# A change to a kernel

A Trainium2 kernel in raw Bass. Each change is traced through the code before it is run; then its result is given, and at the end why.

## The inputs

From the reference program:

~~~python
kernel_name = 'mk_gps_d1_gnn_r16_8e442d'
~~~

The reference program's inputs, by name, type and shape:

~~~text
x: float32 [3125, 256]
src: int32 [50000]
dst: int32 [50000]
edge_type_3: int32 [50000]
L0_gnn_conv_w: float32 [3, 3, 256, 256]
L0_gnn_gru_wih: float32 [3, 768, 256]
L0_gnn_gru_whh: float32 [3, 768, 256]
L0_gnn_gru_bih: float32 [3, 768]
L0_gnn_gru_bhh: float32 [3, 768]
L0_gnn_ln_gamma: float32 [256]
L0_gnn_ln_beta: float32 [256]
L0_mix_Wqkv: float32 [768, 256]
L0_mix_bqkv: float32 [768]
L0_mix_Wproj: float32 [256, 256]
L0_mix_bproj: float32 [256]
L0_mix_temperature: float32 [1, 8, 1, 1]
L0_ffn_Wg: float32 [256, 8]
L0_ffn_bg: float32 [8]
L0_ffn_W1: float32 [8, 256, 1024]
L0_ffn_b1: float32 [8, 1024]
L0_ffn_W2: float32 [8, 1024, 256]
L0_ffn_b2: float32 [8, 256]
~~~

## The kernel

This version passes the check below. Parts that the changes do not touch are left out, as marked.

~~~python
import concourse.bass as bass
from concourse import mybir
from contextlib import ExitStack
F32 = mybir.dt.float32
F16 = mybir.dt.float16
BF16 = mybir.dt.bfloat16
I16 = mybir.dt.int16
I32 = mybir.dt.int32
ALU = mybir.AluOpType
ACT = mybir.ActivationFunctionType
AX = mybir.AxisListType
N, C, E = 3125, 256, 50000
STEPS, TYPES = 3, 3
P = 128
KC = C // P
PT = 112
TILES = 28
NP = PT * TILES
GW = 4 * PT
GROUPS = NP // GW
LAST = N - PT * (TILES - 1)
# ... lines 22 to 32 left out
NB = (EROWS + BATCH) // BATCH
FIRST = NCH - NB * BATCH
SLABS = 9
# ... lines 36 to 39 left out
HEADS, HD = 8, 32
ND = HD // 2 + 1
FEAT = ND * HD + HD + 1
FCH = (FEAT + P - 1) // P
FP = FCH * P
VD = HD + 1
SC = float(HD) ** 0.25
XPT, HID = 8, 1024
HC = HID // P
ST = 2 * P
SLOTS = (2 * NP // ST + XPT) * ST
def counted(eng, sem, base):
    count = [0]
    def step(ins):
        count[0] += 1
        ins.then_inc(sem, 1)
        eng.wait_ge(sem, base + count[0])
        return count[0]
    return step
def scoped(nc, ctx):
    mine = []
    def sem(name):
        mine.append(nc.alloc_semaphore(name))
        return mine[-1]
# ... lines 64 to 68 left out
def gps_layer_kernel(nc, A):
    def sb(name, shape, dt=F32):
        return nc.alloc_sbuf_tensor(name, shape, dt)
    sem = nc.alloc_semaphore
# ... lines 73 to 77 left out
    sums = nc.dram_tensor("h_sums", [NP, C], F32).ap()
# ... lines 79 to 82 left out
    ident = sb("ident", [P, P])
# ... lines 84 to 94 left out
    with nc.Block() as block:
        @block.gpsimd
        def _(e):
            e.memset(ident[:, :], 0.0).then_inc(s_z, 1)
            e.wait_ge(s_z, 1)
            e.affine_select(out=ident[:, :], in_=ident[:, :], compare_op=ALU.not_equal, fill=1.0,
                            base=0, pattern=[[-1, P]], channel_multiplier=1).then_inc(s_c, 1)
            e.memset(ones[:, :], 1.0).then_inc(s_c, 1)
            e.iota(iota_d[:, :], [[1, DT]], base=0, channel_multiplier=0).then_inc(s_c, 1)
# ... lines 104 to 110 left out
    with nc.sbuf_tensor("acc_mix", [PT, TILES, C], F32) as acc:
        with nc.sbuf_tensor("xnT", [P, KC, NP], F32) as xnT:
# ... lines 113 to 116 left out
    with nc.sbuf_tensor("acc", [PT, TILES, C], F32) as acc:
        gnn_out(nc, A, acc, acc_rows, sums)
        ffn(nc, A, acc, ident, ones, slots_in, slots_out, out)
def edge_tables(nc, A, ones, keys, bases, idx0, idx1, tab):
    with ExitStack() as ctx:
        sem = scoped(nc, ctx)
        def sb(name, shape, dt=F32):
            return ctx.enter_context(nc.sbuf_tensor(name, shape, dt))
        def ps(name, shape):
            return ctx.enter_context(nc.psum_tensor(name, shape, F32))
# ... lines 127 to 133 left out
        low, high, span = (sb(f"e_{n}", [1, NB]) for n in ("low", "high", "span"))
# ... lines 135 to 141 left out
        e_set, e_in, e_io, e_d, e_row, e_t, e_lim, e_pl, e_low, e_pb = (sem(f"edge_{n}") for n in (
            "set", "loaded", "iota", "dve", "rows", "turned", "limits", "limits_turned", "lows", "lows_spread"))
        with nc.Block() as block:
# ... lines 145 to 155 left out
            def _(e):
                e.memset(anti[:, :], 0.0).then_inc(e_io, 1)
                e.wait_ge(e_io, 1)
                e.affine_select(out=anti[:, :], in_=anti[:, :], compare_op=ALU.not_equal, fill=1.0,
                                base=1 - P, pattern=[[1, P]], channel_multiplier=1).then_inc(e_io, 1)
            @block.vector
            def _(e):
# ... lines 163 to 172 left out
                e.scalar_tensor_tensor(out=rows[:, 1, :, :], in0=ef[:, 2, :, :], scalar=float(NP), in1=ef[:, 0, :, :], op0=ALU.mult, op1=ALU.add).then_inc(e_row, 1)
# ... lines 174 to 177 left out
                e.tensor_reduce(lim[:, 1, :], target[:, :, :], AX.X, ALU.max).then_inc(e_lim, 1)
                step(e.tensor_scalar(ef[:, 1, :, :], inside[:, :, :], -float(2 * NODST), float(2 * NODST), ALU.mult, ALU.add))
                step(e.tensor_tensor(target[:, :, :], target[:, :, :], ef[:, 1, :, :], ALU.add))
                e.tensor_reduce(lim[:, 0, :], target[:, :, :], AX.X, ALU.min).then_inc(e_lim, 1)
# ... lines 182 to 188 left out
                e.tensor_copy(low3[:, :].rearrange("a (b c) -> a b c", c=BATCH), low[:, :].unsqueeze(2).to_broadcast([1, NB, BATCH])).then_inc(e_low, 1)
# ... lines 190 to 223 left out
def normalise(nc, tag, acc, xnT, ident, load=None, rows=None, cols=None, keep=None):
    with ExitStack() as ctx:
        sem = scoped(nc, ctx)
# ... lines 227 to 231 left out
        xr = ctx.enter_context(nc.sbuf_tensor(f"{tag}_xr", [PT, 2, C], F32))
        pt = [ctx.enter_context(nc.psum_tensor(f"{tag}_pt{i}", [P, KC, 256], F32)) for i in range(2)]
        n_z, n_in, n_d, n_v, n_s, n_x, n_t, n_c, n_o, n_g, n_l, n_b = (sem(f"norm_{tag}_{n}") for n in (
            "zeroed", "loaded", "dve", "var", "std", "rows", "turned", "copied", "stored", "high", "low", "stats"))
        with nc.Block() as block:
            @block.vector
            def _(e):
# ... lines 239 to 241 left out
                with e.Fori(0, TILES) as i:
                    e.bn_stats(stats[:, bass.ds(i, 1), :].rearrange("p a c -> p (a c)"), acc[:, bass.ds(i, 1), :].rearrange("p a c -> p (a c)")).then_inc(n_b, 1)
# ... lines 244 to 252 left out
                with e.Fori(0, TILES // 2) as pair:
                    i = pair * 2
                    for b in range(2):
# ... lines 256 to 258 left out
                        e.tensor_scalar(xr[:, b, :], acc[:, bass.ds(i + b, 1), :].rearrange("p a c -> p (a c)"),
                                        mv[:, bass.ds(i + b, 1), 0], rstd[:, bass.ds(i + b, 1)],
                                        ALU.subtract, ALU.mult).then_inc(n_x, 1)
                        if rows is not None:
                            e.wait_ge(n_g, i + b + 1)
                            e.tensor_tensor(gm[:, bass.ds(i + b, 1), C:2 * C].rearrange("p a c -> p (a c)"), xr[:, b, :],
                                            gm[:, bass.ds(i + b, 1), 0:C].rearrange("p a c -> p (a c)"), ALU.subtract).then_inc(n_l, 1)
            @block.scalar
            def _(e):
                e.wait_ge(n_v, 1)
                e.activation(std[:, :], rstd[:, :], ACT.Sqrt).then_inc(n_s, 1)
                if keep is not None:
                    e.sem_inc(n_g, 2)
                with e.Fori(0, TILES // 2) as pair:
                    i = pair * 2
                    for b in range(2):
                        e.wait_ge(n_x, i + b + 1)
                        if rows is not None:
                            e.activation(gm[:, bass.ds(i + b, 1), 0:C].rearrange("p a c -> p (a c)"), xr[:, b, :], ACT.Copy).then_inc(n_g, 1)
                        if keep is not None:
                            e.activation(keep[:, bass.ds(i + b, 1), :].rearrange("p a c -> p (a c)"), xr[:, b, :], ACT.Copy).then_inc(n_g, 1)
                        e.wait_ge(n_t, i + b + 3)
                        e.activation(xnT[:, :, bass.ds((i + b) * PT, PT)], pt[b][:, :, 0:PT], ACT.Copy).then_inc(n_c, 1)
            @block.tensor
            def _(e):
                e.sem_inc(n_c, 2)
                e.sem_inc(n_t, 2)
                with e.Fori(0, TILES // 2) as pair:
                    i = pair * 2
                    for b in range(2):
                        e.wait_ge(n_x, i + b + 1)
                        e.wait_ge(n_c, i + b + 1)
                        for k in range(KC):
                            last = e.transpose(pt[b][:, k, 0:PT], xr[:, b, k * P:(k + 1) * P], ident[0:PT, 0:PT])
                        last.then_inc(n_t, 1)
            @block.sync
            def _(e):
                if load is not None:
                    n = PT * (TILES - 1)
                    e.dma_start(acc[:, 0:TILES - 1, :], load[0:n, :].rearrange("(i p) c -> p i c", p=PT)).then_inc(n_in, 16)
                    e.wait_ge(n_z, 1)
                    e.dma_start(acc[0:LAST, TILES - 1, :], load[n:N, :]).then_inc(n_in, 16)
                    e.wait_ge(n_l, TILES)
                    e.dma_start(rows.rearrange("(i p) c -> p i c", p=PT), gm[:, :, :]).then_inc(n_o, 16)
                    e.wait_ge(n_c, TILES + 2)
                    e.dma_start(cols, xnT[:, :, :]).then_inc(n_o, 16)
                    e.wait_ge(n_o, 32)
def mix(nc, A, acc, xnT, ident, ones):
    with ExitStack() as ctx:
        m_parts = ctx.enter_context(nc.sbuf_tensor("moments", [P, HEADS * FCH, 3, VD], BF16))
        qT = [ctx.enter_context(nc.sbuf_tensor(f"q_cols{i}", [P, KC, NP], F16)) for i in range(2)]
        mix_moments(nc, A, xnT, ident, ones, m_parts, qT)
        yo = ctx.enter_context(nc.sbuf_tensor("mix_y", [PT, TILES, C], F32))
        mix_queries(nc, ident, m_parts, qT, yo)
        mix_project(nc, A, acc, ident, ones, yo)
def mix_moments(nc, A, xnT, ident, ones, m_parts, qT):
    with ExitStack() as ctx:
        sem = scoped(nc, ctx)
        def sb(name, shape, dt=F32):
            return ctx.enter_context(nc.sbuf_tensor(f"mk_{name}", shape, dt))
        def ps(name, shape):
            return ctx.enter_context(nc.psum_tensor(f"mk_{name}", shape, F32))
# ... lines 321 to 326 stand in the diff
        bkv = sb("bkv", [3, 2 * C])
        part = [sb(f"part{i}", [3, 2 * C], BF16) for i in range(3)]
# ... lines 329 to 358 stand in the diff
            a, b = column(h, 0), column(h, NW)
            cut = (a // 512 + 1) * 512
            return ((a, cut), (cut, b))
        with nc.Block() as block:
            @block.sync
            def _(e):
                e.dma_start(w[:, :, :], A["WqkvT"].rearrange("(k p) n -> p k n", p=P)).then_inc(S["in"], 16)
                e.dma_start(bq2[:, :], A["L0_mix_bqkv"][0:C].rearrange("(k p) -> k p", p=P)).then_inc(S["in"], 16)
                e.dma_start(bkv[:, :], A["L0_mix_bqkv"][C:3 * C].rearrange("(a n) -> a n", a=1).to_broadcast([3, 2 * C])).then_inc(S["in"], 16)
                e.dma_start(temp[:, :], A["L0_mix_temperature"].rearrange("a h b c -> (a b c) h").to_broadcast([P, HEADS])).then_inc(S["in"], 16)
            @block.gpsimd
# ... lines 370 to 412 stand in the diff
                    for h in range(0, HEADS, 2):
                        for half in range(2):
# ... lines 415 to 425 stand in the diff
                        h, c = (15 * m + j) // FCH, (15 * m + j) % FCH
                        r = 64 * (h % 2)
                        o = column(h, c * P)
                        mm = e.matmul(pm[m][:, j * VD:(j + 1) * VD], sums[:, o:o + P], ident[:, r:r + VD], start=(j == 0), stop=True, skip_group_check=True)
# ... lines 430 to 497 stand in the diff
                e.memset(sums[:, :], 0.0)
                e.memset(one[:, :, :], 1.0)
                e.memset(ones3[:, :], 1.0)
                for b in range(2):
                    e.memset(vf[b][:, :, 0:1], 1.0 / N)
                    e.memset(F[b][:, :, NF:NW], 1.0)
                e.wait_ge(S["in"], 16 * 4)
                step(e.tensor_copy(part[0][:, :], bkv[:, :]))
                step(e.tensor_tensor(left[:, :], bkv[:, :], part[0][:, :], ALU.subtract))
                step(e.tensor_copy(part[1][:, :], left[:, :]))
                step(e.tensor_tensor(left[:, :], left[:, :], part[1][:, :], ALU.subtract))
                step(e.tensor_copy(part[2][:, :], left[:, :]))
                step(e.tensor_scalar(three[:, :], part[0][:, :], ident[0:3, 0:1], None, ALU.mult))
                step(e.scalar_tensor_tensor(out=three[:, :], in0=part[1][:, :], scalar=ident[0:3, 1:2], in1=three[:, :], op0=ALU.mult, op1=ALU.add))
                step(e.scalar_tensor_tensor(out=bias3[:, :], in0=part[2][:, :], scalar=ident[0:3, 2:3], in1=three[:, :], op0=ALU.mult, op1=ALU.add))
                e.sem_inc(S["biased"], 1)
                step(e.tensor_tensor(tsq[:, :], temp[:, :], temp[:, :], ALU.mult))
                step(e.tensor_scalar(factor[:, :, :], tsq[:, :].unsqueeze(2).to_broadcast([P, HEADS, FCH]), 1.0 / 16, None, ALU.mult))
                for c in (0, FCH - 1):
                    step(e.tensor_scalar(factor[0:HD, :, c], factor[0:HD, :, c], 0.5, None, ALU.mult))
# ... lines 518 to 591 stand in the diff
                    step(e.tensor_copy(M[:, 15 * m:15 * m + n, :], pm[m][:, 0:n * VD].rearrange("p (u e) -> p u e", e=VD)))
                step(e.tensor_tensor(M[:, :, :], M[:, :, :], factor[:, :, :].rearrange("p h c -> p (h c)").unsqueeze(2).to_broadcast([P, HEADS * FCH, VD]), ALU.mult))
                step(e.tensor_copy(m_parts[:, :, 0, :], M[:, :, :]))
                step(e.tensor_tensor(M[:, :, :], M[:, :, :], m_parts[:, :, 0, :], ALU.subtract))
                step(e.tensor_copy(m_parts[:, :, 1, :], M[:, :, :]))
                step(e.tensor_tensor(m_parts[:, :, 2, :], M[:, :, :], m_parts[:, :, 1, :], ALU.subtract))
def mix_queries(nc, ident, m_parts, qT, yo):
    with ExitStack() as ctx:
        sem = scoped(nc, ctx)
        def sb(name, shape, dt=F32):
            return ctx.enter_context(nc.sbuf_tensor(f"mq_{name}", shape, dt))
        def ps(name, shape):
            return ctx.enter_context(nc.psum_tensor(f"mq_{name}", shape, F32))
        HPC = P // HD
        wrap = sb("wrap", [P, HPC, HD + HD // 2])
        sel = sb("sel", [P, HPC, FP], F16)
        rep = sb("rep", [P, HPC, P], F16)
        ones_row = sb("ones_row", [1, GW], F16)
        one_rows = sb("one_rows", [1, P], F16)
        a = [sb(f"a{b}", [P, GW]) for b in range(2)]
        F = [sb(f"F{c}", [P, GW]) for c in range(FCH)]
        zero = sb("zero", [1, P], F16)
        zero_y = sb("zero_y", [1, 4 * 3 * VD], F16)
        Fh = [[sb(f"Fh{b}{c}", [P, GW], F16) for c in range(FCH)] for b in range(2)]
        Fl = [[sb(f"Fl{b}{c}", [P, GW], F16) for c in range(FCH)] for b in range(2)]
        yr = sb("yr", [PT, 4, 1])
        ysum = sb("ysum", [PT, 4, VD])
        pa = ps("pa", [P, GW])
        pb = [ps(f"pb{c}", [P, GW]) for c in range(FCH)]
        py = [ps(f"py{b}", [PT, 4, 3, VD]) for b in range(2)]
        S = {n: sem(f"mq_{n}") for n in ("set", "ready", "a", "a_out", "b", "feat", "f_hi", "f_lo", "f_lo_pool", "y", "recip", "y_out")}
        TURNS = GROUPS * HEADS
        ON_POOL = (0, 1, 3)
        ON_DVE = [c for c in range(FCH) if c not in ON_POOL]
        def rows(c):
            return 2 * HD if c == FCH - 1 else P
        def turns(body, lead):
            def run(e):
                if lead:
                    lead(e, 0, 0)
                with e.Fori(0, TURNS // 2 - 1) as p:
# ... lines 633 to 637 left out
        with nc.Block() as block:
            @block.vector
            def _(e):
                step = counted(e, S["set"], 0)
                for hh in range(HPC):
                    step(e.tensor_copy(wrap[:, hh, 0:HD], ident[:, hh * HD:(hh + 1) * HD]))
                    step(e.tensor_copy(wrap[:, hh, HD:HD + HD // 2], ident[:, hh * HD:hh * HD + HD // 2]))
                step(e.memset(sel[:, :, :], 0.0))
                w4 = wrap[:, :, :].ap
                win = bass.AP(wrap[:, :, :].tensor, wrap[:, :, :].offset, [list(w4[0]), [HD + HD // 2, HPC], [1, ND], [1, HD]])
                for hh in range(HPC):
                    step(e.tensor_copy(sel[:, hh, 0:ND * HD].rearrange("p (d m) -> p d m", d=ND), win[:, hh, :, :]))
# ... lines 650 to 663 left out
                def low(e, w, b, c):
                    e.wait_ge(S["f_hi"], w * FCH + c + 1 + FCH)
                    e.wait_ge(S["y"], w + 1)
                    e.tensor_tensor(Fl[b][c][0:rows(c), :], F[c][0:rows(c), :], Fh[b][c][0:rows(c), :], ALU.subtract).then_inc(S["f_lo"], 1)
                def features(e, w, b):
                    e.wait_ge(S["a_out"], w + 2)
                    for c in range(FCH):
# ... lines 671 to 677 left out
                        e.tensor_tensor(F[c][0:rows(c), :], a[b][0:rows(c), :], pb[c][0:rows(c), :], ALU.mult).then_inc(S["feat"], 1)
# ... lines 679 to 682 left out
                def answer(e, w, b, more):
# ... lines 684 to 687 left out
                    e.tensor_reduce(ysum[:, :, :], py[b][:, :, :, :].rearrange("p t i e -> p t e i"), AX.X, ALU.add).then_inc(S["recip"], 1)
                    e.wait_ge(S["recip"], w * 2 + 1)
                    e.reciprocal(yr[:, :, :], ysum[:, :, 0:1]).then_inc(S["recip"], 1)
                    e.wait_ge(S["recip"], w * 2 + 2)
                    g, h = w // HEADS, w % HEADS
                    e.tensor_tensor(yo[:, bass.ds(g * 4, 4), bass.ds(h * HD, HD)], ysum[:, :, 1:VD],
                                    yr[:, :, :].to_broadcast([PT, 4, HD]), ALU.mult).then_inc(S["y_out"], 1)
                turns(answer, features)(e)
            @block.scalar
            def _(e):
                e.sem_inc(S["a_out"], 1)
                e.sem_inc(S["f_hi"], FCH)
                def high(e, w, b):
                    e.wait_ge(S["a"], w + 1)
                    e.wait_ge(S["feat"], w * FCH + 1)
                    e.activation(a[b][:, :], pa[:, :], ACT.Copy).then_inc(S["a_out"], 1)
                    for c in range(FCH):
                        e.wait_ge(S["feat"], w * FCH + c + 1 + FCH + 1)
                        e.wait_ge(S["y"], w + 1)
                        e.activation(Fh[b][c][0:rows(c), :], F[c][0:rows(c), :], ACT.Copy).then_inc(S["f_hi"], 1)
# ... lines 708 to 712 left out
            def _(e):
                e.sem_inc(S["f_lo_pool"], len(ON_POOL))
                def low(e, w, b):
                    for c in ON_POOL:
                        e.wait_ge(S["f_hi"], w * FCH + c + 1 + FCH)
                        e.wait_ge(S["y"], w + 1)
                        e.tensor_tensor(Fl[b][c][0:rows(c), :], F[c][0:rows(c), :], Fh[b][c][0:rows(c), :], ALU.subtract).then_inc(S["f_lo_pool"], 1)
# ... lines 720 to 724 left out
            def _(e):
# ... lines 726 to 730 left out
                def factor(e, w, bank, s, o, last_chunk):
                    g, h = w // HEADS, w % HEADS
                    for i in range(2):
                        mm = e.matmul(bank[:, :], s[:, bass.ds(h % HPC, 1), o:o + P].rearrange("p a c -> p (a c)"),
                                      qT[i][:, bass.ds(h // HPC, 1), bass.ds(g * GW, GW)].rearrange("p a c -> p (a c)"),
                                      start=(i == 0), stop=(i == 1 and not last_chunk))
                    if last_chunk:
                        mm = e.matmul(bank[:, :], one_rows[:, :], ones_row[:, :], start=False, stop=True)
# ... lines 739 to 742 left out
                def multiply(e, w, b, c):
# ... lines 744 to 752 left out
                    for t in range(4):
                        for f, parts in ((Fh, 3), (Fl, 2)):
                            mm = e.matmul(py[b][:, t, 0:parts, :].rearrange("p i e -> p (i e)"), f[b][c][:, t * PT:(t + 1) * PT],
# ... lines 756 to 762 left out
                def body(e, w, b, more):
                    if more:
                        vector(e, w + 1, 1 - b)
                    for c in range(FCH):
                        if more:
                            rotated(e, w + 1, 1 - b, c)
                        mm = multiply(e, w, b, c)
                    mm.then_inc(S["y"], 1)
                turns(body, lead)(e)
def mix_project(nc, A, acc, ident, ones, yo):
    with ExitStack() as ctx:
        sem = scoped(nc, ctx)
        def sb(name, shape, dt=F32):
            return ctx.enter_context(nc.sbuf_tensor(f"mp_{name}", shape, dt))
        def ps(name, shape):
            return ctx.enter_context(nc.psum_tensor(f"mp_{name}", shape, F32))
# ... lines 779 to 784 left out
        S = {n: sem(f"mp_{n}") for n in ("in", "ys", "turned", "yT", "sum", "added")}
# ... lines 786 to 794 left out
        with nc.Block() as block:
# ... lines 796 to 800 left out
            def _(e):
                def turn(e, i, b):
                    e.wait_ge(S["turned"], i + 1)
                    e.activation(ys[b][:, :], yo[:, bass.ds(i, 1), :].rearrange("p a c -> p (a c)"), ACT.Copy).then_inc(S["ys"], 1)
                def body(e, i, b, more):
                    if more:
                        turn(e, i + 1, 1 - b)
                    e.wait_ge(S["turned"], i + 3)
                    e.wait_ge(S["sum"], i + 1)
                    e.activation(yT[b][:, :, :], pt[b][:, :, :], ACT.Copy).then_inc(S["yT"], 1)
# ... lines 811 to 813 left out
            def _(e):
                e.sem_inc(S["turned"], 2)
                e.sem_inc(S["sum"], 2)
                e.wait_ge(S["in"], 32)
                def turn(e, i, b):
                    e.wait_ge(S["ys"], i + 1)
                    e.wait_ge(S["yT"], i + 1)
                    for k in range(KC):
                        mm = e.transpose(pt[b][:, k, :], ys[b][:, k * P:(k + 1) * P], ident[0:PT, 0:PT])
# ... lines 823 to 842 left out
def gnn_weights(nc, A, products, acc, acc_rows):
    with ExitStack() as ctx:
        sem = scoped(nc, ctx)
        wm = ctx.enter_context(nc.sbuf_tensor("gw_wm", [P, TYPES, STEPS, KC, C], F32))
        wi = ctx.enter_context(nc.sbuf_tensor("gw_wi", [P, TYPES, KC, 3 * C], F32))
        wc = [ctx.enter_context(nc.sbuf_tensor(f"gw_wc{s}", [P, TYPES, KC, 3 * C], F32)) for s in range(STEPS)]
        pw = [ctx.enter_context(nc.psum_tensor(f"gw_pw{i}", [P, 384], F32)) for i in range(4)]
        w_in = [sem(f"gw_in{t}") for t in range(TYPES)]
        w_mm, w_cp, w_st, w_acc = sem("gw_product"), sem("gw_copied"), sem("gw_stored"), sem("gw_parked")
        with nc.Block() as block:
# ... lines 853 to 866 left out
            def _(e):
                n = 0
                for t in range(TYPES):
                    e.wait_ge(w_in[t], 16 * (STEPS + 1))
                    for s in range(STEPS):
                        for m in range(KC):
                            for q in range(2):
                                if n >= 4:
                                    e.wait_ge(w_cp, n - 3)
                                for k in range(KC):
                                    mm = e.matmul(pw[n % 4][:, :], wm[:, t, s, k, m * P:(m + 1) * P], wi[:, t, k, q * 384:(q + 1) * 384], start=(k == 0), stop=(k == KC - 1))
# ... lines 878 to 893 left out
def gnn(nc, A, tables, cols, idx0, idx1, keys, bases, tab, iota_keys, ident, sums, products):
    with ExitStack() as ctx:
        def sb(name, shape, dt=F32):
            return ctx.enter_context(nc.sbuf_tensor(f"g_{name}", shape, dt))
# ... lines 898 to 913 left out
def gnn_step(nc, A, s, tables, cols, idx, keys, bases, tab, iota_keys, ident, sums, products, B):
    last_step = s == STEPS - 1
    with ExitStack() as ctx:
        sem = scoped(nc, ctx)
        def sb(name, shape, dt=F32):
            return ctx.enter_context(nc.sbuf_tensor(f"g{s}_{name}", shape, dt))
        def ps(name, shape):
            return ctx.enter_context(nc.psum_tensor(f"g{s}_{name}", shape, F32))
        names = ("w_in", "b_in", "set", "onehot", "batch", "added", "tables", "paced", "cleared", "ended", "pr", "pz", "pi", "ph", "r", "z", "t1", "t2", "n", "d",
                 "dz", "hnew", "turn", "rows_hi", "rows_lo", "hsum", "row_store", "col_store", "base_in")
        S = {n: sem(f"g{s}_{n}") for n in names}
# ... lines 925 to 929 left out
        base = sb("base", [P, KC, GW]) if last_step else None
# ... lines 931 to 949 left out
        def pe_batches(e, r, pos):
            for b in range(batches_before(pos - 1), batches_before(pos)):
# ... lines 952 to 954 left out
                for c in range(BATCH):
                    for part in range(2):
                        for k in range(KC):
                            o = part * C + k * P
                            mm = e.matmul(pg[:, k * TYPES:(k + 1) * TYPES, :].rearrange("p t d -> p (t d)"), ring[:, b % SLABS, c, o:o + P], onehot[:, b % 3, c, :],
                                          start=(c == 0 and part == 0 and k == 0), stop=(c == BATCH - 1 and part == 1 and k == KC - 1), skip_group_check=True)
                mm.then_inc(S["batch"], 1)
        def pe_unit(e, r, v):
            g, u = v // NU, v % NU
            t, m = u // KC, u % KC
            for i, (p, gate, halves, done, free) in enumerate(((pr, 0, (0, 1), "pr", "r"), (ph, 2, (0,), "ph", "t1"),
# ... lines 966 to 973 left out
                for half in halves:
                    for k in range(KC):
                        w = (wh, wc)[half][:, t, k, gate * C + m * P:gate * C + m * P + P]
                        x = hT[g % 2][:, t, k, :] if half == 0 else agg[:, k * TYPES + t, node(g):node(g) + GW]
                        mm = e.matmul(p[:, :], w, x, start=(half == halves[0] and k == 0), stop=(half == halves[-1] and k == KC - 1))
                mm.then_inc(S[done], 1)
        def pe_turn(e, r, v):
# ... lines 981 to 989 left out
            for b in range(2):
# ... lines 991 to 993 left out
                for c in range(2):
                    for k in range(KC):
                        mm = e.transpose(ptr[b][:, c, k * P:(k + 1) * P], src[:, k, (2 * b + c) * PT:(2 * b + c + 1) * PT], ident[:, :])
# ... lines 997 to 1162 left out
                    e.tensor_tensor(brz[:, :, :], bi[:, :, :], bh[:, :, :], ALU.add).then_inc(S["set"], 1)
                else:
                    e.sem_inc(S["set"], 1)
# ... lines 1166 to 1192 left out
def gnn_out(nc, A, acc, acc_rows, sums):
    with ExitStack() as ctx:
        sem = scoped(nc, ctx)
        def sb(name, shape, dt=F32):
            return ctx.enter_context(nc.sbuf_tensor(f"go_{name}", shape, dt))
# ... lines 1198 to 1257 left out
def ffn_gate(nc, A, xnT, ones, choice, slots_in, slots_out):
    with ExitStack() as ctx:
        sem = scoped(nc, ctx)
        def sb(name, shape, dt=F32):
            return ctx.enter_context(nc.sbuf_tensor(f"fg_{name}", shape, dt))
# ... lines 1263 to 1332 left out
def ffn_route(nc, ones, choice, pos, first_tile, rows, slots_in):
    with ExitStack() as ctx:
        sem = scoped(nc, ctx)
        def sb(name, shape, dt=F32):
            return ctx.enter_context(nc.sbuf_tensor(f"fr_{name}", shape, dt))
        io_i, io = sb("io_i", [PT, XPT], I32), sb("io", [PT, XPT])
        before = sb("before", [PT, PT])
# ... lines 1340 to 1346 left out
        base = sb("base", [1, XPT])
        offset = sb("offset", [1, TILES, XPT])
# ... lines 1349 to 1354 left out
        with nc.Block() as block:
            @block.gpsimd
            def _(e):
# ... lines 1358 to 1361 left out
                e.affine_select(out=before[:, :], in_=before[:, :], compare_op=ALU.is_gt, fill=0.0,
                                base=0, pattern=[[1, PT]], channel_multiplier=-1).then_inc(r_io, 1)
# ... lines 1364 to 1405 left out
def ffn_turn(nc, ident, slots_in, slotsT):
    with ExitStack() as ctx:
        sem = scoped(nc, ctx)
# ... lines 1409 to 1413 left out
        turned, copied = sem("ft_turned"), sem("ft_copied")
        H = PART // 2
        with nc.Block() as block:
# ... lines 1417 to 1424 left out
            def _(e):
                e.sem_inc(turned, 2 * H)
                e.sem_inc(copied, 2)
                with e.Fori(0, LOADS // 2) as pair:
                    for b in range(2):
                        n = pair * 2 + b
                        e.wait_ge(loaded[b], pair * 16 + 16)
                        for q in range(H):
                            e.wait_ge(copied, n * H + q + 1)
                            for k in range(KC):
                                for a in range(2):
                                    mm = e.transpose(pt[q % 2][:, k, a * P:(a + 1) * P], xr[b][:, 2 * q + a, k * P:(k + 1) * P], ident[:, :])
# ... lines 1437 to 1443 left out
def ffn_experts(nc, A, slotsT, first_tile, slots_out):
    with ExitStack() as ctx:
        sem = scoped(nc, ctx)
        def sb(name, shape, dt=F32):
            return ctx.enter_context(nc.sbuf_tensor(f"f_{name}", shape, dt))
# ... lines 1449 to 1458 left out
        x_b, x_p1, x_h, x_p2, x_y, x_done = (sem(f"ffn_{n}") for n in ("bias", "hidden_sum", "hidden", "expert_sum", "rows", "expert_done"))
# ... lines 1460 to 1529 left out
        sem = scoped(nc, ctx)
# ... lines 1531 to 1586 left out
~~~

## The check

Each version is built for the chip and then run in the instruction-level simulator with its race detector on. The run must end, and the outputs must be finite and agree with the reference within bounds. A version can fail by a data race, a semaphore race, a deadlock, NaN or inf, wrong values, a read of memory that it has not written, or a refusal by the build. The simulator fills memory that was never written with NaN and refuses most reads of bytes that still belong to an earlier tile.

## Change 1, to the kernel above

~~~diff
--- before.py
+++ after.py
@@ -321,6 +321,10 @@
         NF = ND * HD + HD
         NW = NF + 1
         HH = HEADS // 2
+        KTILES = (NP + P - 1) // P
+        KLAST = N - P * (KTILES - 1)
+        def kt(i):
+            return min(P, NP - i * P)
         w = sb("w", [P, KC, 3 * C])
         bq = sb("bq", [P, KC])
         bq2 = sb("bq2", [KC, P])
@@ -329,30 +333,29 @@
         left = sb("left", [3, 2 * C])
         three = sb("three", [3, 2 * C])
         bias3 = sb("bias3", [3, 2 * C], BF16)
-        ones3 = sb("ones3", [3, PT], BF16)
+        ones3 = sb("ones3", [3, P], BF16)
         block_sum = sb("block_sum", [P, P // HD])
-        block_ones = sb("block_ones", [P, P // HD, HD])
         temp = sb("temp", [P, HEADS])
         tsq = sb("tsq", [P, HEADS])
         factor = sb("factor", [P, HEADS, FCH])
         M = sb("M", [P, HEADS * FCH, VD])
-        mask = sb("mask", [PT, 1])
-        one = sb("one", [PT, HEADS, 1])
-        qc = [sb(f"qc{b}", [P, GW]) for b in range(2)]
-        qs = [sb(f"qs{b}", [P, GW]) for b in range(2)]
-        qr = [sb(f"qr{b}", [P, GW]) for b in range(2)]
-        qn = [sb(f"qn{b}", [P, GW]) for b in range(2)]
-        sq = [sb(f"sq{b}", [PT, C]) for b in range(2)]
-        ss = [sb(f"ss{b}", [PT, 3, HEADS]) for b in range(2)]
-        ext = [sb(f"ext{b}", [PT, HEADS, HD + HD // 2]) for b in range(2)]
-        F = [sb(f"F{b}", [PT, HEADS, NW]) for b in range(2)]
-        vf = [sb(f"vf{b}", [PT, HEADS, VD]) for b in range(2)]
+        mask = sb("mask", [P, 1])
+        one = sb("one", [P, HEADS, 1])
+        qc = [sb(f"qc{m}", [P, GW]) for m in range(KC)]
+        qs = [sb(f"qs{m}", [P, GW]) for m in range(KC)]
+        qn = [sb(f"qn{m}", [P, GW]) for m in range(KC)]
+        qr = sb("qr", [PT, 4, HEADS])
+        qx = sb("qx", [PT, 4, HEADS, HD])
+        sq = [sb(f"sq{b}", [P, C]) for b in range(2)]
+        ss = [sb(f"ss{b}", [P, 3, HEADS]) for b in range(2)]
+        ext = [sb(f"ext{b}", [P, HEADS, HD + HD // 2]) for b in range(2)]
+        F = [sb(f"F{b}", [P, HEADS, NW]) for b in range(2)]
+        vf = [sb(f"vf{b}", [P, HEADS, VD]) for b in range(2)]
         sums = sb("sums", [P, 5 * 512])
         pm = [ps(f"pm{i}", [P, 512]) for i in range(5)]
-        pkv = [ps(f"pkv{b}", [PT, 2 * C]) for b in range(2)]
-        S = {n: sem(f"mk_{n}") for n in ("in", "zero", "mask", "set", "biased", "bq_sum", "bq", "q_sum", "q_out", "q_norm", "q_root", "q_dve", "q_new", "q_hi", "q_lo",
+        pkv = [ps(f"pkv{b}", [P, 2 * C]) for b in range(2)]
+        S = {n: sem(f"mk_{n}") for n in ("in", "zero", "mask", "set", "biased", "bq_sum", "bq", "q_sum", "q_out", "q_norm", "q_root", "q_dve", "q_spread", "q_new", "q_hi", "q_lo",
                                          "kv", "sq", "v", "ss", "root", "small", "ext", "wrap", "linear", "feat", "mm", "sums", "turned", "out")}
-        QT = GROUPS * KC
         def column(h, f):
             return (h // 2) * NW + f
         def pieces(h):
@@ -370,43 +373,63 @@
             def _(e):
                 e.memset(mask[:, :], 1.0 / N).then_inc(S["zero"], 1)
                 e.wait_ge(S["zero"], 1)
-                e.affine_select(out=mask[:, :], in_=mask[:, :], compare_op=ALU.is_ge, fill=0.0, base=LAST - 1,
+                e.affine_select(out=mask[:, :], in_=mask[:, :], compare_op=ALU.is_ge, fill=0.0, base=KLAST - 1,
                                 pattern=[[0, 1]], channel_multiplier=-1).then_inc(S["mask"], 1)
             @block.tensor
             def _(e):
                 def project(i):
+                    n = kt(i)
                     if i >= 2:
                         e.wait_ge(S["sq"], i - 1)
                         e.wait_ge(S["v"], i - 1)
                         e.wait_ge(S["ext"], i - 1)
                     for k in range(KC):
-                        e.matmul(pkv[i % 2][:, :], xnT[:, k, i * PT:(i + 1) * PT], w[:, k, C:3 * C], start=(k == 0), stop=False)
-                    e.matmul(pkv[i % 2][:, :], ones3[:, :], bias3[:, :], start=False, stop=True).then_inc(S["kv"], 1)
-                def query(n):
-                    g, m = n // KC, n % KC
-                    if n >= 2:
-                        e.wait_ge(S["q_out"], 2 * (n - 1))
-                    for k in range(KC):
-                        mm = e.matmul(pm[n % 2][:, 0:GW], w[:, k, m * P:(m + 1) * P], xnT[:, k, g * GW:(g + 1) * GW], start=(k == 0), stop=(k == KC - 1))
-                    mm.then_inc(S["q_sum"], 1)
-                def norm(n):
-                    e.wait_ge(S["q_out"], 2 * (n + 1))
-                    if n >= 2:
-                        e.wait_ge(S["q_root"], n - 1)
-                    e.matmul(pm[2 + n % 2][:, 0:GW], block_ones[:, :, :].rearrange("p a b -> p (a b)"), qs[n % 2][:, :], start=True, stop=True).then_inc(S["q_norm"], 1)
+                        e.matmul(pkv[i % 2][0:n, :], xnT[:, k, i * P:i * P + n], w[:, k, C:3 * C], start=(k == 0), stop=False)
+                    e.matmul(pkv[i % 2][0:n, :], ones3[:, 0:n], bias3[:, :], start=False, stop=True).then_inc(S["kv"], 1)
+                def query(g):
+                    if g >= 2:
+                        e.wait_ge(S["q_out"], 4 * (g - 1))
+                    for m in range(KC):
+                        for k in range(KC):
+                            mm = e.matmul(pm[2 * (g % 2) + m][:, 0:GW], w[:, k, m * P:(m + 1) * P], xnT[:, k, g * GW:(g + 1) * GW], start=(k == 0), stop=(k == KC - 1))
+                        mm.then_inc(S["q_sum"], 1)
+                def norm(g):
+                    e.wait_ge(S["q_out"], 4 * (g + 1))
+                    if g:
+                        e.wait_ge(S["q_root"], g)
+                    for t in range(4):
+                        for m in range(KC):
+                            mm = e.matmul(pm[4][0:PT, t * HEADS + 4 * m:t * HEADS + 4 * m + 4], qs[m][:, t * PT:(t + 1) * PT], block_sum[:, :], start=True, stop=True)
+                    mm.then_inc(S["q_norm"], 1)
+                def spread(g):
+                    e.wait_ge(S["q_dve"], 3 * (g + 1))
+                    if g:
+                        e.wait_ge(S["q_new"], 2 * g)
+                    for m in range(KC):
+                        for t in range(4):
+                            mm = e.matmul(pkv[m][:, t * PT:(t + 1) * PT], qx[:, t, 4 * m:4 * m + 4, :].rearrange("p h d -> p (h d)"), ident[0:PT, 0:PT], start=True, stop=True)
+                        mm.then_inc(S["q_spread"], 1)
                 e.wait_ge(S["in"], 16 * 4)
                 e.matmul(pm[4][:, 0:KC], bq2[:, :], ident[0:KC, 0:KC], start=True, stop=True).then_inc(S["bq_sum"], 1)
                 e.wait_ge(S["set"], 1)
-                for n in range(QT):
-                    query(n)
-                    if n:
-                        norm(n - 1)
-                norm(QT - 1)
+                e.wait_ge(S["bq"], 1)
+                query(0)
+                for g in range(GROUPS):
+                    if g + 1 < GROUPS:
+                        query(g + 1)
+                    norm(g)
+                    if g:
+                        spread(g - 1)
+                spread(GROUPS - 1)
                 e.wait_ge(S["biased"], 1)
+                e.wait_ge(S["q_new"], 2 * GROUPS)
                 project(0)
                 project(1)
-                e.wait_ge(S["q_root"], QT)
-                for i in range(TILES):
+                e.wait_ge(S["q_root"], GROUPS)
+                for i in range(KTILES):
+                    n = kt(i)
+                    if i + 2 < KTILES:
+                        project(i + 2)
                     e.wait_ge(S["v"], i + 1)
                     e.wait_ge(S["linear"], i + 1)
                     e.wait_ge(S["feat"], i + 1)
@@ -415,11 +438,9 @@
                             for d in range(2):
                                 a, b = pieces(h + d)[half]
                                 f = a - column(h + d, 0)
-                                mm = e.matmul(pm[a // 512][64 * d:64 * d + VD, a % 512:a % 512 + b - a], vf[i % 2][:, h + d, :], F[i % 2][:, h + d, f:f + b - a],
-                                              start=(i == 0 and a % 512 == 0), stop=(i == TILES - 1), skip_group_check=True)
+                                mm = e.matmul(pm[a // 512][64 * d:64 * d + VD, a % 512:a % 512 + b - a], vf[i % 2][0:n, h + d, :], F[i % 2][0:n, h + d, f:f + b - a],
+                                              start=(i == 0 and a % 512 == 0), stop=(i == KTILES - 1), skip_group_check=True)
                     mm.then_inc(S["mm"], 1)
-                    if i + 2 < TILES:
-                        project(i + 2)
                 e.wait_ge(S["sums"], 10)
                 for m in range(3):
                     for j in range(min(15, HEADS * FCH - 15 * m)):
@@ -430,68 +451,70 @@
                     mm.then_inc(S["turned"], 1)
             @block.scalar
             def _(e):
-                def query(n):
-                    m = n % KC
-                    e.wait_ge(S["q_sum"], n + 1)
-                    if n >= 2:
-                        e.wait_ge(S["q_norm"], n - 1)
-                        e.wait_ge(S["q_new"], n - 1)
-                    e.activation(qs[n % 2][:, :], pm[n % 2][:, 0:GW], ACT.Square, bias=bq[:, m:m + 1]).then_inc(S["q_out"], 1)
-                    e.activation(qc[n % 2][:, :], pm[n % 2][:, 0:GW], ACT.Identity, bias=bq[:, m:m + 1]).then_inc(S["q_out"], 1)
-                def root(n):
-                    e.wait_ge(S["q_norm"], n + 1)
-                    if n >= 2:
-                        e.wait_ge(S["q_new"], n - 1)
-                    e.activation(qr[n % 2][:, :], pm[2 + n % 2][:, 0:GW], ACT.Sqrt, scale=1.0 / (16 * SC * SC)).then_inc(S["q_root"], 1)
-                def high(n):
-                    g, m = n // KC, n % KC
-                    e.wait_ge(S["q_new"], n + 1)
-                    e.activation(qT[0][:, m, g * GW:(g + 1) * GW], qn[n % 2][:, :], ACT.Copy).then_inc(S["q_hi"], 1)
+                def query(g):
+                    for m in range(KC):
+                        e.wait_ge(S["q_sum"], KC * g + m + 1)
+                        if g:
+                            e.wait_ge(S["q_norm"], g)
+                            e.wait_ge(S["q_new"], KC * (g - 1) + m + 1)
+                        p = pm[2 * (g % 2) + m][:, 0:GW]
+                        e.activation(qs[m][:, :], p, ACT.Square, bias=bq[:, m:m + 1]).then_inc(S["q_out"], 1)
+                        e.activation(qc[m][:, :], p, ACT.Identity, bias=bq[:, m:m + 1]).then_inc(S["q_out"], 1)
+                def root(g):
+                    e.wait_ge(S["q_norm"], g + 1)
+                    if g:
+                        e.wait_ge(S["q_spread"], KC * g)
+                    e.activation(qr[:, :, :], pm[4][0:PT, 0:4 * HEADS].rearrange("p (t h) -> p t h", h=HEADS), ACT.Sqrt, scale=1.0 / (16 * SC * SC)).then_inc(S["q_root"], 1)
+                def high(g):
+                    for m in range(KC):
+                        e.wait_ge(S["q_new"], KC * g + m + 1)
+                        e.activation(qT[0][:, m, g * GW:(g + 1) * GW], qn[m][:, :], ACT.Copy).then_inc(S["q_hi"], 1)
                 def spread(i):
+                    n = kt(i)
                     e.wait_ge(S["kv"], i + 1)
                     if i >= 2:
                         e.wait_ge(S["ss"], i - 1)
                         e.wait_ge(S["mm"], i - 1)
-                    e.activation(sq[i % 2][:, :], pkv[i % 2][:, 0:C], ACT.Square).then_inc(S["sq"], 1)
-                    v = pkv[i % 2][:, C:2 * C].rearrange("p (h d) -> p h d", h=HEADS)
-                    if i < TILES - 1:
-                        e.activation(vf[i % 2][:, :, 1:VD], v, ACT.Copy, scale=1.0 / N).then_inc(S["v"], 1)
+                    e.activation(sq[i % 2][0:n, :], pkv[i % 2][0:n, 0:C], ACT.Square).then_inc(S["sq"], 1)
+                    v = pkv[i % 2][0:n, C:2 * C].rearrange("p (h d) -> p h d", h=HEADS)
+                    if i < KTILES - 1:
+                        e.activation(vf[i % 2][0:n, :, 1:VD], v, ACT.Copy, scale=1.0 / N).then_inc(S["v"], 1)
                     else:
                         e.wait_ge(S["mask"], 1)
-                        e.activation(vf[i % 2][:, :, 1:VD], v, ACT.Identity, scale=mask[:, 0:1])
-                        e.activation(vf[i % 2][:, :, 0:1], one[:, :, :], ACT.Identity, scale=mask[:, 0:1]).then_inc(S["v"], 1)
+                        e.activation(vf[i % 2][0:n, :, 1:VD], v, ACT.Identity, scale=mask[0:n, 0:1])
+                        e.activation(vf[i % 2][0:n, :, 0:1], one[0:n, :, :], ACT.Identity, scale=mask[0:n, 0:1]).then_inc(S["v"], 1)
                 def scale(i):
+                    n = kt(i)
                     e.wait_ge(S["ss"], i + 1)
-                    e.activation(ss[i % 2][:, 1, :], ss[i % 2][:, 0, :], ACT.Sqrt, scale=1.0 / (16 * SC * SC)).then_inc(S["root"], 1)
+                    e.activation(ss[i % 2][0:n, 1, :], ss[i % 2][0:n, 0, :], ACT.Sqrt, scale=1.0 / (16 * SC * SC)).then_inc(S["root"], 1)
                 def copies(i):
+                    n = kt(i)
                     e.wait_ge(S["ext"], i + 1)
-                    e.activation(ext[i % 2][:, :, HD:HD + HD // 2], ext[i % 2][:, :, 0:HD // 2], ACT.Copy).then_inc(S["wrap"], 1)
-                    e.activation(F[i % 2][:, :, ND * HD:NF], ext[i % 2][:, :, 0:HD], ACT.Copy).then_inc(S["linear"], 1)
+                    e.activation(ext[i % 2][0:n, :, HD:HD + HD // 2], ext[i % 2][0:n, :, 0:HD // 2], ACT.Copy).then_inc(S["wrap"], 1)
+                    e.activation(F[i % 2][0:n, :, ND * HD:NF], ext[i % 2][0:n, :, 0:HD], ACT.Copy).then_inc(S["linear"], 1)
                 e.wait_ge(S["bq"], 1)
-                for n in range(QT + 2):
-                    if n < QT:
-                        query(n)
-                    if 0 < n <= QT:
-                        root(n - 1)
-                    if n > 1:
-                        high(n - 2)
+                query(0)
+                for g in range(GROUPS):
+                    root(g)
+                    if g + 1 < GROUPS:
+                        query(g + 1)
+                    high(g)
                 spread(0)
                 scale(0)
-                for i in range(TILES):
-                    if i + 1 < TILES:
+                for i in range(KTILES):
+                    if i + 1 < KTILES:
                         spread(i + 1)
                     copies(i)
-                    if i + 1 < TILES:
+                    if i + 1 < KTILES:
                         scale(i + 1)
                 for m in range(5):
-                    e.wait_ge(S["mm"], TILES)
+                    e.wait_ge(S["mm"], KTILES)
                     e.activation(sums[0:VD, m * 512:min((m + 1) * 512, HH * NW)], pm[m][0:VD, 0:min(512, HH * NW - m * 512)], ACT.Copy).then_inc(S["sums"], 1)
             @block.vector
             def _(e):
                 step = counted(e, S["small"], 0)
                 for hh in range(P // HD):
                     step(e.tensor_reduce(block_sum[:, hh:hh + 1], ident[:, hh * HD:(hh + 1) * HD], AX.X, ALU.add))
-                step(e.tensor_copy(block_ones[:, :, :], block_sum[:, :].unsqueeze(2).to_broadcast([P, P // HD, HD])))
                 e.sem_inc(S["set"], 1)
                 e.wait_ge(S["bq_sum"], 1)
                 e.tensor_copy(bq[:, :], pm[4][:, 0:KC]).then_inc(S["bq"], 1)
@@ -518,74 +541,82 @@
                 step(e.tensor_scalar(factor[HD:2 * HD, :, FCH - 1], temp[HD:2 * HD, :], SC ** 2, None, ALU.mult))
                 step(e.memset(factor[2 * HD:P, :, FCH - 1], 0.0))
                 step(e.memset(factor[2 * HD:2 * HD + 1, :, FCH - 1], 16 * SC ** 4))
-                def query(n):
-                    g, m = n // KC, n % KC
-                    q = counted(e, S["q_dve"], 2 * n)
-                    e.wait_ge(S["q_root"], n + 1)
-                    q(e.tensor_scalar(qr[n % 2][:, :], qr[n % 2][:, :], 1e-12 / (4 * SC * SC), None, ALU.max))
-                    q(e.reciprocal(qr[n % 2][:, :], qr[n % 2][:, :]))
-                    if n >= 2:
-                        e.wait_ge(S["q_hi"], n - 1)
-                        e.wait_ge(S["q_lo"], n - 1)
-                    e.wait_ge(S["q_out"], 2 * (n + 1))
-                    e.tensor_tensor(qn[n % 2][:, :], qc[n % 2][:, :], qr[n % 2][:, :], ALU.mult).then_inc(S["q_new"], 1)
-                def low(n):
-                    g, m = n // KC, n % KC
-                    e.wait_ge(S["q_hi"], n + 1)
-                    e.tensor_tensor(qT[1][:, m, g * GW:(g + 1) * GW], qn[n % 2][:, :], qT[0][:, m, g * GW:(g + 1) * GW], ALU.subtract).then_inc(S["q_lo"], 1)
+                def inverse_norm(g):
+                    q = counted(e, S["q_dve"], 3 * g)
+                    e.wait_ge(S["q_root"], g + 1)
+                    q(e.tensor_scalar(qr[:, :, :], qr[:, :, :], 1e-12 / (4 * SC * SC), None, ALU.max))
+                    q(e.reciprocal(qr[:, :, :], qr[:, :, :]))
+                    q(e.tensor_copy(qx[:, :, :, :], qr[:, :, :].unsqueeze(3).to_broadcast([PT, 4, HEADS, HD])))
+                def query(g):
+                    for m in range(KC):
+                        if g:
+                            e.wait_ge(S["q_hi"], KC * (g - 1) + m + 1)
+                            e.wait_ge(S["q_lo"], KC * (g - 1) + m + 1)
+                        e.wait_ge(S["q_out"], 4 * g + 2 * m + 2)
+                        e.wait_ge(S["q_spread"], KC * g + m + 1)
+                        e.tensor_tensor(qn[m][:, :], qc[m][:, :], pkv[m][:, 0:GW], ALU.mult).then_inc(S["q_new"], 1)
+                def low(g):
+                    for m in range(KC):
+                        e.wait_ge(S["q_hi"], KC * g + m + 1)
+                        e.tensor_tensor(qT[1][:, m, g * GW:(g + 1) * GW], qn[m][:, :], qT[0][:, m, g * GW:(g + 1) * GW], ALU.subtract).then_inc(S["q_lo"], 1)
                 def squares(i):
+                    n = kt(i)
                     e.wait_ge(S["sq"], i + 1)
                     if i >= 2:
                         e.wait_ge(S["ext"], i - 1)
-                    e.tensor_reduce(ss[i % 2][:, 0, :], sq[i % 2][:, :].rearrange("p (h d) -> p h d", h=HEADS), AX.X, ALU.add).then_inc(S["ss"], 1)
+                    e.tensor_reduce(ss[i % 2][0:n, 0, :], sq[i % 2][0:n, :].rearrange("p (h d) -> p h d", h=HEADS), AX.X, ALU.add).then_inc(S["ss"], 1)
                 def inverse(i):
+                    n = kt(i)
                     r = counted(e, S["out"], 2 * i)
                     e.wait_ge(S["root"], i + 1)
-                    r(e.tensor_scalar(ss[i % 2][:, 2, :], ss[i % 2][:, 1, :], 1e-12 / (4 * SC), None, ALU.max))
-                    r(e.reciprocal(ss[i % 2][:, 2, :], ss[i % 2][:, 2, :]))
+                    r(e.tensor_scalar(ss[i % 2][0:n, 2, :], ss[i % 2][0:n, 1, :], 1e-12 / (4 * SC), None, ALU.max))
+                    r(e.reciprocal(ss[i % 2][0:n, 2, :], ss[i % 2][0:n, 2, :]))
                 def extend(i):
+                    n = kt(i)
                     if i >= 2:
                         e.wait_ge(S["feat"], i - 1)
                         e.wait_ge(S["linear"], i - 1)
                     e.wait_ge(S["kv"], i + 1)
-                    e.tensor_tensor(ext[i % 2][:, :, 0:HD], pkv[i % 2][:, 0:C].rearrange("p (h d) -> p h d", h=HEADS),
-                                    ss[i % 2][:, 2, :].unsqueeze(2).to_broadcast([PT, HEADS, HD]), ALU.mult).then_inc(S["ext"], 1)
+                    e.tensor_tensor(ext[i % 2][0:n, :, 0:HD], pkv[i % 2][0:n, 0:C].rearrange("p (h d) -> p h d", h=HEADS),
+                                    ss[i % 2][0:n, 2, :].unsqueeze(2).to_broadcast([n, HEADS, HD]), ALU.mult).then_inc(S["ext"], 1)
                 def features(i, h):
+                    n = kt(i)
                     x = ext[i % 2]
-                    a = x[:, :, :].ap
+                    a = x[0:n, :, :].ap
                     W = HD + HD // 2
-                    turned = bass.AP(x[:, :, :].tensor, x[:, h:h + 1, :].offset, [list(a[0]), [W, 2], [1, ND], [1, HD]])
+                    turned = bass.AP(x[0:n, :, :].tensor, x[0:n, h:h + 1, :].offset, [list(a[0]), [W, 2], [1, ND], [1, HD]])
                     if h == 0:
                         e.wait_ge(S["wrap"], i + 1)
                         if i >= 2:
                             e.wait_ge(S["mm"], i - 1)
-                    ins = e.tensor_tensor(F[i % 2][:, h:h + 2, 0:ND * HD].rearrange("p h (d j) -> p h d j", d=ND),
-                                          x[:, h:h + 2, 0:HD].unsqueeze(2).to_broadcast([PT, 2, ND, HD]), turned, ALU.mult)
+                    ins = e.tensor_tensor(F[i % 2][0:n, h:h + 2, 0:ND * HD].rearrange("p h (d j) -> p h d j", d=ND),
+                                          x[0:n, h:h + 2, 0:HD].unsqueeze(2).to_broadcast([n, 2, ND, HD]), turned, ALU.mult)
                     if h == HEADS - 2:
                         ins.then_inc(S["feat"], 1)
-                for n in range(QT + 1):
-                    if n < QT:
-                        query(n)
-                    if n:
-                        low(n - 1)
+                inverse_norm(0)
+                for g in range(GROUPS):
+                    query(g)
+                    if g + 1 < GROUPS:
+                        inverse_norm(g + 1)
+                    low(g)
                 squares(0)
                 inverse(0)
                 extend(0)
-                for i in range(TILES):
-                    if i + 1 < TILES:
+                for i in range(KTILES):
+                    if i + 1 < KTILES:
                         squares(i + 1)
                     features(i, 0)
                     features(i, 2)
-                    if i + 1 < TILES:
+                    if i + 1 < KTILES:
                         inverse(i + 1)
                     features(i, 4)
-                    if i + 1 < TILES:
+                    if i + 1 < KTILES:
                         extend(i + 1)
                     features(i, 6)
                 for m in range(5):
-                    e.wait_ge(S["mm"], TILES)
+                    e.wait_ge(S["mm"], KTILES)
                     e.tensor_copy(sums[64:64 + VD, m * 512:min((m + 1) * 512, HH * NW)], pm[m][64:64 + VD, 0:min(512, HH * NW - m * 512)]).then_inc(S["sums"], 1)
-                step = counted(e, S["out"], 2 * TILES)
+                step = counted(e, S["out"], 2 * KTILES)
                 for m in range(3):
                     n = min(15, HEADS * FCH - 15 * m)
                     e.wait_ge(S["turned"], m + 1)
~~~

### Trace

1. The hunks in order.
 - Constants: KTILES = (3136+127)//128 = 25, KLAST = 3125-128*24 = 53, kt(24) = 3136-3072 = 64.
 - Buffers: ones3, mask, one, sq, ss, ext, F, vf, pkv grow from 112 to 128 partitions. block_ones and the paired qr go; qr [112,4,8] and qx [112,4,8,32] arrive; qc, qs, qn are indexed by m. Semaphore q_spread is new.
 - gpsimd: mask base becomes KLAST-1.
 - tensor: query, norm, the new spread, and the kv loop with project(i+2) moved ahead of the moment matmuls.
 - scalar: query, root, high and the kv helpers take n rows.
 - vector: inverse_norm, query, low, and the kv helpers.

2. Shapes and banks. GW = 448. pm is 5 banks, and pkv [128,512] fp32 is 2 KiB each, 2 banks, so 7 of 8 banks. In norm the columns t*8+4*m..+4 reach 32, the output has 112 partitions, qs[m][:, t*112..] is K=128 by M=112, and block_sum is [128,4]. All operands are fp32 in SBUF and the output is PSUM. In spread lhsT is qx[:, t, 4m:4m+4, :] as [112,128], rhs is ident[0:112,0:112], out [128,112]; that transposes qx, so pkv[m][h*32+d, node] = 4*SC/norm. Column (h d) of half m matches the partitions of qc[m]. Values agree.

3. Accumulation bits. Does start=True on each small piece clear earlier columns of pm[4]? The Trainium skill's PSUM page states first_mm clears bits over the bank and not data. Each piece is one start/stop matmul, so no later add depends on a bit. In spread likewise. This closes.

4. Space. Removed per partition: block_ones 512 B, two qr at 1792 B = 3584 B. Added: qr 128 B, qx 4096 B, ones3 32 B. Net about +160 B; the partition-count change adds no bytes per partition. Growth is small.

5. Tensor startup. pm[4][:,0:2] is written for bq_sum; vector copies it and increments bq; tensor then waits bq>=1 before query(0), so norm(0)'s write to pm[4] follows that read. set>=1 follows block_sum, written with counted steps. Closed by `e.wait_ge(S["bq"], 1)`.

6. q loop, group 0. PE query(0) writes pm[0], pm[1], q_sum 1, 2. ACT query(0): q_sum>=1, q_out 1, 2; q_sum>=2, q_out 3, 4. PE query(1) writes pm[2], pm[3] with no wait; those banks are fresh. norm(0): q_out>=4; q_norm 1. ACT root(0): q_norm>=1 reads pm[4], writes qr, q_root 1. DVE inverse_norm(0): q_dve 1..3. PE then goes to g=1: query(2) waits q_out>=4, which guards pm[0], pm[1]; met. norm(1) waits q_out>=8, so ACT query(1) must run: it needs q_sum>=3, q_norm>=1, q_new>=1. Does q_new 1 come before spread(0)?

7. Following that. q_new is raised by DVE query(0), which waits `e.wait_ge(S["q_spread"], KC * g + m + 1)`, i.e. q_spread>=1. q_spread comes from PE spread(0), issued in `if g: spread(g - 1)` at g=1, after norm(1). PE queue: query(0), query(1), norm(0), query(2), norm(1), spread(0). norm(1) waits `e.wait_ge(S["q_out"], 4 * (g + 1))` = 8. q_out 5 to 8 come from ACT query(1), which waits `e.wait_ge(S["q_new"], KC * (g - 1) + m + 1)` = 1. So the chain is: norm(1) waits q_out 8; ACT query(1) at m=0 waits q_new 1; DVE query(0) waits q_spread 1; spread(0) sits behind norm(1) in the tensor queue. Does any other increment of these semaphores exist? The diff's printed lines show q_new raised only in DVE query, q_out only in ACT query, q_spread only in PE spread; none is pre-incremented with sem_inc. The unprinted spans in mix_moments are context lines around constants and cannot be assumed to add one.

8. Testing whether the order was misread. The tensor body is `query(g+1)`, `norm(g)`, `if g: spread(g-1)`. At g=0: query(1), norm(0), no spread. At g=1: query(2), norm(1), spread(0). The ACT body: query(0), then root(0), query(1), high(0). The q_new wait sits under `if g:`, so g=1 requires q_new >= KC*0+0+1 = 1. The guard exists because qc[m] is single-buffered per m, and qn(0) reads it. The wait values are therefore real: query(1) cannot enter until the product of group 0 has read qc[0]. Waits sit in the engine's program order, so PE cannot pass norm(1)'s wait to reach spread(0), and ACT cannot pass query(1). The cycle has four members and no exit.

9. Remaining q places, briefly. root(g) waiting q_spread>=2g and spread waiting q_dve>=3(g+1) protect qr and qx. But inverse_norm(g+1) rewrites qx after q_root g+2, itself after q_spread 2(g+1), so qx is safe. pkv reuse in spread waits q_new 2g. Semaphore q_dve is counted from 3g. These are consistent and do not open the cycle.

10. The kv loop. project(i+2) is issued before moment matmul i; it waits sq, v and ext of i+1. ext(i+1) is DVE extend(i+1), after features(i,4), itself behind features(i,0), which waits wrap(i+1) and mm>=i-1. mm i-1 is raised in an earlier trip, so this order makes progress. spread(i+1) on ACT waits mm>=i, raised in trip i-1. No second cycle appears here.

11. The last tile. n = 64, rows 53..63 are masked by base 52 with channel multiplier -1: partition p kept for 52-p>=0, 53 rows. vf column 0 and columns 1.. are rewritten with the mask for 64 rows, and matmuls take 0:n. xnT columns 3072..3136 exist. The two ACT writes to vf touch disjoint columns, and increments sit on the second; ScalarE is a strict FIFO queue per the Trainium skill's PSUM page.

12. Weighing. Space, shapes, values and bits show no fault. The circular wait in step 7 holds on every schedule, because each member is a fixed wait in a fixed engine order, and it is met early, at the second group, before anything in the kv loop runs. The forecast is a hang in the query phase: PE at q_out>=8, ACT at q_new>=1, DVE at q_spread>=1.

Verdict before the run: it deadlocks (chance of passing: 3 in 100).

### Result

The version deadlocked.

~~~text
DeadlockException: Deadlock detected!
simulate(): machine quiescent with 8 timeline(s) still parked — deadlock:
  Core 0: DVE waits for PE, PE waits for ACT, ACT waits for DVE.
  The program has branches, so an instruction said to be still to come may never run.
  Core 0: DVE is stuck at I-1796 (TensorTensor, kernel.py:557): mk_q_spread (Sem115) is 0 and must be >= 1. PE I-562 (Matmult, kernel.py:410) would add 1, but comes 12 instructions after I-549, where PE is stuck; 13 more instructions would add to it.
  Core 0: PE is stuck at I-549 (EventSemaphore, just before kernel.py:402): mk_q_out (Sem111) is 4 and must be >= 8. ACT I-1374 (Activation, kernel.py:461) would add 1, but ACT is stuck at it; 23 more instructions would add to it.
  Core 0: ACT is stuck at I-1374 (Activation, kernel.py:461): mk_q_new (Sem116) is 0 and must be >= 1. DVE I-1796 (TensorTensor, kernel.py:557) would add 1, but DVE is stuck at it; 13 more instructions would add to it.
  Core 0: PL is stuck at I-2415 (EventSemaphore, just before kernel.py:65): barrier_Pool_Activation_PE_DVE_SP_gather (Sem96) is 1 and must be >= 4. SP I-2425 (Drain) would add 1, but comes 1 instruction after I-2413, where SP is stuck; 110 more instructions would add to it.
  Core 0: SP is stuck at I-2413 (EventSemaphore, just after kernel.py:371): barrier_Pool_Activation_PE_DVE_SP_release (Sem97) is 0 and must be >= 1. PL I-2416 (EventSemaphore, just before kernel.py:65) would ad
~~~

## Trying a fix

Step 7 found this cycle: PE at `mk_q_out` 4 of 8, ACT at `mk_q_new` 0 of 1, DVE at `mk_q_spread` 0 of 1. The repair must issue `spread(g - 1)` ahead of `norm(g)`; swapping them leaves every buffer guard intact.

~~~diff
--- before.py
+++ after.py
@@ -418,7 +418,7 @@
                     if g + 1 < GROUPS:
                         query(g + 1)
-                    norm(g)
                     if g:
                         spread(g - 1)
+                    norm(g)
                 spread(GROUPS - 1)
                 e.wait_ge(S["biased"], 1)
~~~

At g=1, `spread(0)` needs only q_dve 3, which `root(0)` and `inverse_norm(0)` allow. It lets DVE raise q_new to 2, ACT raise q_out to 8, and then `norm(1)` run; later groups repeat this through `spread(GROUPS - 1)`. The guards on qr, qx, qc and pkv are unchanged, and no space is added. The remaining risk is a fault in the kv loop or in values that the hang hid; by count, both look sound. Chance of passing: 88 in 100.

The patched version passed the check.

The pass confirms that the ring is open for all 7 groups and that the kv loop behind it runs to the end; the patched version was not run on a chip. The swap cures the fault. It gives up issuing `norm(g)` ahead of `spread(g - 1)`, an overlap that the `qc` guard never allowed. "The repair must issue" claims too much: by the printed waits, a second `qc` set, with its reuse wait moved back one group, also opens the ring.

## Why change 1 failed

The rule, from the code and the message, is that an engine cannot pass its own unmet wait, so work that releases a buffer must not sit behind work that waits for that release. Before the change the product took its factor straight from `qr`, with no later tensor work in between, so the reuse wait on `qc` closed no ring. A chip would stall at the same three waits, since they are semaphore waits in fixed queues; not run.

The trace in hindsight. Step 7 decided it, and step 8's recheck of the issue order holds. Step 8's four members are the four pieces of work that step 7 names; they sit on the three engines of the message's ring, since norm(1) and spread(0) are both on PE.

Three steps are false in a detail that the verdict does not rest on. Step 1 counts ones3 among the buffers that grow in partitions; it keeps 3 partitions and its columns grow from 112 to 128, as step 4 counts. Step 10 ties project(i+2) to extend(i+1); the waits are for counts i+1 of sq, v and ext, which tile i raises, so the ext count comes from extend(i).

Step 7 speaks of unprinted spans in `mix_moments`; there are none, since every line of it that the listing drops stands in the diff. Its doubt about other increments is settled: the message leaves 14, 24 and 14 adders for q_spread, q_out and q_new, which with the 4 already counted on q_out are all that the printed loops issue over 7 groups. Steps 9 to 11, on later groups and the kv loop, were not reached in the failing run; the patched version ran through them and passed, which agrees with their finding of no second fault.

To carry over. The reuse wait on `qc` has the same value as before the change, where `n % 2` equals m; what is new is that the product that meets it needs `spread`, issued one group late. When a change makes the release of a buffer depend on work that an engine issues late, follow the reuse wait through every engine's queue up to the first reuse, here the second group.
